# A change to a kernel

A Trainium2 kernel in raw Bass. Each change is traced through the code before it is run; then its result is given, and at the end why.

## The inputs

The reference program's inputs, by name, type and shape:

~~~text
x: float32 [6250, 96]
src: int32 [200000]
dst: int32 [200000]
edge_attr_96: float32 [200000, 96]
L0_gnn_W: float32 [96, 96]
L0_gnn_att_src: float32 [96]
L0_gnn_att_dst: float32 [96]
L0_gnn_bias: float32 [96]
L1_gnn_W_pre: float32 [96, 96]
L1_gnn_b_pre: float32 [96]
L1_gnn_W1: float32 [96, 96]
L1_gnn_b1: float32 [96]
L1_gnn_W2: float32 [96, 96]
L1_gnn_b2: float32 [96]
~~~

## The kernel

This version passes the check below. Parts that the changes do not touch are left out, as marked.

~~~python
from contextlib import ExitStack
import concourse.bass as bass
from concourse import mybir
FP32 = mybir.dt.float32
INT32 = mybir.dt.int32
ALU = mybir.AluOpType
ACT = mybir.ActivationFunctionType
AX = mybir.AxisListType
P = 128
TILES = 8
SLOTS = 5
RING = 3
WIN = 72
FAR = 2.0 ** 50
NEG = -1e30
SLOPE = 0.2
EPS = 1e-5
CB = 4
def gnn(nc, x, src, dst, edge_attr, w0, att_src, att_dst, bias0, w_pre, b_pre, w1, b1, w2, b2, out):
    N, D = x.shape
    E = src.shape[0]
    GE = P * TILES
    GROUPS = -(-E // GE)
    ROUNDS = (GROUPS - 1) // SLOTS
    LAST = GROUPS - 1
    LAST_P = (E - LAST * GE) // TILES
    assert LAST == ROUNDS * SLOTS and LAST_P * TILES == E - LAST * GE
    D1 = D + 1
    D2 = D + 2
    CN = CB * P
    CHUNKS = -(-N // CN)
    LAST_N = N - (CHUNKS - 1) * CN
    assert LAST_N <= P and CHUNKS % RING == 1
    FULL = N // P
    NP = CHUNKS * CN
    assert NP >= N + WIN
    TG = GROUPS // 2
    assert GROUPS == 2 * TG and TG <= P
    MAXW = -(-(N - 1) // WIN)
    BITS = N.bit_length()
    ctx = ExitStack()
    with ctx:
        def sb(name, shape, dt=FP32):
            return ctx.enter_context(nc.sbuf_tensor(name, shape, dt))
        def sem(name):
            return ctx.enter_context(nc.semaphore(name))
        def sems(name, n):
            return [sem(f"{name}{i}") for i in range(n)]
        table0 = nc.dram_tensor("table0", (N, D2), FP32, kind="Internal").ap()
        table1 = nc.dram_tensor("table1", (N, D), FP32, kind="Internal").ap()
        iota = sb("iota", [P, NP], mybir.dt.int16)
        adst = sb("adst", [P, NP])
        peak = sb("peak", [P, NP])
        acc = sb("acc", [D1, NP])
        x1 = sb("x1", [P, NP // P, D])
        src_i = sb("src_i", [P, SLOTS, TILES], INT32)
        dst_i = sb("dst_i", [P, SLOTS, TILES], INT32)
        rows = sb("rows", [P, SLOTS, TILES * D2])
        attr = sb("attr", [P, SLOTS, TILES * D])
        onehot = sb("onehot", [P, SLOTS, TILES * WIN])
        other = sb("other", [P, TILES * WIN])
        score = sb("score", [P, TILES * WIN])
        weight = sb("weight", [P, TILES * WIN])
        top = sb("top", [P, WIN])
        top_col = sb("top_col", [WIN, 1])
        top_diag = sb("top_diag", [WIN, WIN])
        cand = sb("cand", [P, WIN])
        newp = sb("newp", [P, WIN])
        drop = sb("drop", [D1, WIN])
        fade = sb("fade", [D1, WIN])
        fade_x = sb("fade_x", [D1, WIN])
        onehot_x = sb("onehot_x", [P, TILES * WIN])
        no_node = sb("no_node", [P, TILES], INT32)
        far_dst = sb("far_dst", [P, SLOTS, TILES])
        ident = sb("ident", [P, P])
        ones = sb("ones", [P, P])
        zeros = sb("zeros", [P, P])
        w0x = sb("w0x", [D1, D2])
        w0t = sb("w0t", [D, D])
        att = sb("att", [D, 2])
        w0att = sb("w0att", [D, 2])
        w0dst = sb("w0dst", [D, P])
        w0both = sb("w0both", [D, P])
        turn_b = sb("turn_b", [D1, D1])
        w_prex = sb("w_prex", [D1, D])
        w1s = sb("w1s", [D, D])
        w2s = sb("w2s", [D, D])
        b1s = sb("b1s", [D, 1])
        b2s = sb("b2s", [D, 1])
        xs = sb("xs", [P, RING, CB * D])
        colw = sb("colw", [D1, RING, CN])
        colv = sb("colv", [D1, RING, CN])
        zcol = sb("zcol", [P, RING, CN])
# ... lines 94 to 120 left out
        bank = [ctx.enter_context(nc.psum_tensor(f"bank{i}", [P, 512], FP32)) for i in range(8)]
# ... lines 122 to 136 left out
        s_v = sem("s_v")
# ... lines 138 to 178 left out
            def __init__(self, n):
                self.src = sems(f"e{n}_src", SLOTS)
                self.dst = sems(f"e{n}_dst", SLOTS)
                self.attr = sems(f"e{n}_attr", SLOTS)
                self.rows = sems(f"e{n}_rows", SLOTS)
                self.go = sem(f"e{n}_go")
                self.free = sem(f"e{n}_free")
                self.pad = sem(f"e{n}_pad")
                self.acc = sem(f"e{n}_acc")
                self.v = sem(f"e{n}_v")
        class Top:
            def __init__(self, n):
                self.top = sem(f"{n}_top")
                self.topt = sem(f"{n}_topt")
                self.away = sem(f"{n}_away")
                self.diag = sem(f"{n}_diag")
                self.topb = sem(f"{n}_topb")
                self.score = sem(f"{n}_score")
                self.w = sem(f"{n}_w")
        e0, e1 = Edge(0), Edge(1)
        t0, tx = Top("t0"), Top("tx")
        x0_acc, x1_acc = sem("x0_acc"), sem("x1_acc")
# ... lines 201 to 203 left out
        p_top, px_top = bank[0][0:WIN, 0:P], bank[3][0:WIN, 0:P]
        p_topb, px_topb = bank[1][:, 0:WIN], bank[4][:, 0:WIN]
        p_acc0, px_acc0 = bank[2][0:D1, 0:WIN], bank[5][0:D1, 0:WIN]
        p_node, p_node2 = bank[6], bank[7]
        p_acc1, px_acc1 = [bank[i][0:D, 0:WIN] for i in range(SLOTS)], bank[5][0:D, 0:WIN]
        assert SLOTS <= 5
        def by_tile(t):
            return t.rearrange("p (j n) -> p j n", j=TILES)
        def rows0(u):
            return rows[:, u, :].rearrange("p (j d) -> p j d", j=TILES)
        def rows1(u):
            return rows[:, u, 0:TILES * D].rearrange("p (j d) -> p j d", j=TILES)
        def over_tiles(t):
            return t[:, None, :].broadcast_to([P, TILES, WIN])
        def over_window(t):
            return t[:, :, None].broadcast_to([P, TILES, WIN])
        def by_block(t, w=D):
            return t[:, 0:CB * w].rearrange("p (b d) -> p b d", d=w)
        def columns(c):
            return bass.ds(c * CN, CN)
        def groups(eng, body, after_round=None):
            with eng.Fori(0, ROUNDS) as it:
                for u in range(SLOTS):
                    body(it * SLOTS + u, it, u)
                if after_round:
                    after_round(it)
            return body(LAST, ROUNDS, 0)
        chunk_regs = {}
        def due(eng, k, body):
            n = eng.value_load(due_tab[0:1, 0, bass.ds(k, 1)], min_val=0, max_val=CHUNKS - 1)
            with eng.If(n > 0):
                first = eng.value_load(due_tab[0:1, 1, bass.ds(k, 1)], min_val=0, max_val=CHUNKS - 2)
                if eng not in chunk_regs:
                    chunk_regs[eng] = eng.alloc_register("chunk")
                chunk_reg = chunk_regs[eng]
                eng.reg_mov(chunk_reg, first)
                with eng.Fori(0, n):
                    body(eng.snap(chunk_reg, min_val=0, max_val=CHUNKS - 2))
                    eng.reg_add(chunk_reg, chunk_reg, 1)
        def rest(eng, body):
            due(eng, ROUNDS, body)
            body(CHUNKS - 1, 1)
        def nodes(c, blocks):
            return bass.ds(c * CN, blocks * P)
        def chunks(eng, *stages, enter=None):
            most = max(lead for lead, _ in stages)
            rounds = (CHUNKS - most) // RING
            def peeled(t):
                for lead, body in stages:
                    if 0 <= t + lead < CHUNKS:
                        body(t + lead, (t + lead) % RING)
# ... lines 255 to 264 left out
        class Steps:
            def __init__(self, eng, s, base, most):
                self.eng, self.s, self.base, self.n, self.most = eng, s, base, 0, most
            def step(self, ins):
                self.n += 1
                assert self.n <= self.most
                ins.then_inc(self.s, 1)
            def wait(self, n=None):
                self.eng.wait_ge(self.s, self.base + (n or self.n))
            def link(self, ins):
                self.step(ins)
                self.wait()
            def done(self):
                assert self.n == self.most
        block = ctx.enter_context(nc.Block())
        @block.sync
        def _(sp):
# ... lines 282 to 290 left out
            sp.dma_start(w_prex[0:D, :], w_pre).then_inc(s_w, 16)
            sp.dma_start(w_prex[D:D1, :], b_pre.rearrange("(a d) -> a d", a=1)).then_inc(s_w, 16)
            sp.dma_start(w1s[:, :], w1).then_inc(s_w, 16)
            sp.dma_start(w2s[:, :], w2).then_inc(s_w, 16)
            sp.dma_start(b1s[:, :], b1.rearrange("(d a) -> d a", a=1)).then_inc(s_w, 16)
            sp.dma_start(b2s[:, :], b2.rearrange("(d a) -> d a", a=1)).then_inc(s_w, 16)
            sp.wait_ge(s_turn, 1)
            sp.dma_start(turn_b[D:D1, 0:D], bias0.rearrange("(a d) -> a d", a=1)).then_inc(s_bias, 16)
            def store_table():
                sp.sem_inc(a_free, RING)
# ... lines 301 to 311 left out
            def load_edges(e, attrs):
                def body(g, it, u):
                    n = LAST_P * TILES if g is LAST else GE
                    m = n // TILES
                    sp.wait_ge(e.free, g + 1)
                    sp.dma_start(src_i[0:m, u, :], src[bass.ds(g * GE, n)].rearrange("(p j) -> p j", j=TILES))\
                        .then_inc(e.src[u], 16)
# ... lines 319 to 329 left out
            groups(sp, load_edges(e0, False))
            sp.wait_ge(e0.free, GROUPS + SLOTS)
            groups(sp, load_edges(e1, True))
        @block.gpsimd
        def _(pool):
            pool.memset(ident[:, :], 0.0).then_inc(s_const, 1)
            pool.wait_ge(s_const, 1)
            pool.affine_select(out=ident[:, :], in_=ident[:, :], compare_op=ALU.not_equal, fill=1.0,
# ... lines 338 to 340 left out
            def gather(e, table, width):
                def body(g, it, u):
                    pool.wait_ge(e.src[u], 16 * (it + 1))
                    pool.sem_inc(e.go, 1)
                    for j in range(TILES):
                        pool.indirect_dma_start(rows[:, u, j * width:(j + 1) * width], None, table,
                                                bass.IndirectOffsetOnAxis(ap=src_i[:, u, j:j + 1], axis=0))\
                            .then_inc(e.rows[u], 16)
                return body
# ... lines 350 to 356 left out
        def _(act):
# ... lines 358 to 368 left out
            def turned(c, u):
                act.wait_ge(a_t, c + 1)
                act.activation(colw[0:D, u, :], bank[u][0:D, :], ACT.Copy).then_inc(a_tc, 1)
            def back_copied(c, u):
                act.wait_ge(a_h, c + 1)
                act.activation(acc[:, columns(c)], bank[3 + u][0:D1, :], ACT.Copy).then_inc(a_hc, 1)
            def columns0(c, u):
                act.wait_ge(a_col, c + 1)
                act.activation(adst[:, columns(c)], bank[u][:, :], ACT.Copy)
                act.activation(zcol[:, u, :], bank[3 + u][:, :], ACT.Copy, scale=SLOPE).then_inc(a_colc, 1)
# ... lines 379 to 381 left out
            def away(g, it, u):
                first = act.value_load(win_tab[0:1, 0, bass.ds(g, 1)], min_val=0, max_val=(MAXW + 1) << BITS)
                act.reg_alu(act_lo, first, (1 << BITS) - 1, ALU.bitwise_and)
                lo = act.snap(act_lo, min_val=0, max_val=N - 1)
                act.wait_ge(e0.dst[u], 16 * (it + 1))
                act.activation(far_dst[:, u, :], dst_i[:, u, :], ACT.Copy, scale=-FAR).then_inc(e0_far, 1)
                act.wait_ge(e0_far, g + 1)
                for j in range(TILES):
                    last = act.activation(by_tile(onehot[:, u, :])[:, j, :], iota[:, bass.ds(lo, WIN)], ACT.Square,
                                          scale=FAR, bias=far_dst[:, u, j:j + 1])
                last.then_inc(t0.away, 1)
            act_lo = act.alloc_register("window")
            def weights(g, it, u):
                if g is not LAST:
                    away(g + 1, it + (u + 1) // SLOTS, (u + 1) % SLOTS)
                act.wait_ge(t0.score, g + 1)
                act.activation(fade[:, :], drop[:, :], ACT.Exp)
                act.activation(weight[:, :], score[:, :], ACT.Exp).then_inc(t0.w, 1)
                further = act.value_load(win_tab[0:1, 1, bass.ds(g, 1)], min_val=0, max_val=MAXW)
                with act.If(further > 0):
                    before = act.value_load(win_tab[0:1, 2, bass.ds(g, 1)], min_val=0, max_val=GROUPS * MAXW)
                    with act.Fori(0, further) as k:
                        act.wait_ge(tx.score, before + k + 1)
                        act.activation(fade_x[:, :], drop[:, :], ACT.Exp)
                        act.activation(weight[:, :], score[:, :], ACT.Exp).then_inc(tx.w, 1)
            act.wait_ge(s_tab, 2)
            def middle(c, blocks=CB):
                act.wait_ge(m_rden, c + 1)
                for b in range(blocks):
                    last = act.activation(rowu[:, 0, b * D:(b + 1) * D], p_node[:, b * D1:b * D1 + D], ACT.Tanh,
                                          scale=rden[:, 0, b:b + 1])
                last.then_inc(m_th, 1)
                act.wait_ge(m_var, c + 1)
                act.activation(var[:, 1, 0:blocks], var[:, 0, 0:blocks], ACT.Sqrt).then_inc(m_dev, 1)
                act.wait_ge(m_x1t, c + 1)
                act.activation(colw[0:D, 0, 0:blocks * P], p_node2[0:D, 0:blocks * P], ACT.Copy).then_inc(m_colw, 1)
                act.wait_ge(m_h, c + 1)
                act.activation(rowt[:, 0, 0:blocks * D], p_node2[:, 0:blocks * D], ACT.Gelu).then_inc(m_g, 1)
                act.wait_ge(m_g, c + 1)
                store(table1, c, blocks).then_inc(m_st, 16)
                act.activation(x1[:, bass.ds(c * CB, blocks), :], by_block(xs[:, 0, :])[:, 0:blocks, :], ACT.Copy)\
                    .then_inc(m_kept, 1)
                act.wait_ge(m_st, 16 * (c + 1))
            def store(dram, c, blocks):
                if blocks == CB:
                    return act.dma_start(dram[bass.ds(c * CN, CN), :].rearrange("(b p) d -> p b d", p=P),
                                         by_block(rowt[:, 0, :]))
                return act.dma_start(dram[c * CN:N, :], rowt[0:LAST_N, 0, 0:D])
            away(0, 0, 0)
            groups(act, weights, lambda it: due(act, it, middle))
            rest(act, middle)
            def final(c, blocks=CB):
                act.wait_ge(f_y1, c + 1)
                act.activation(colw[0:D, 0, 0:blocks * P], p_node[0:D, 0:blocks * P], ACT.Gelu, bias=b1s[:, 0:1])\
                    .then_inc(f_g1, 1)
                act.wait_ge(f_y2, c + 1)
                act.activation(colv[0:D, 0, 0:blocks * P], p_node2[0:D, 0:blocks * P], ACT.Gelu, bias=b2s[:, 0:1])\
                    .then_inc(f_g2, 1)
                act.wait_ge(f_var, c + 1)
                act.activation(var[:, 1, 0:blocks], var[:, 0, 0:blocks], ACT.Sqrt).then_inc(f_dev, 1)
                act.wait_ge(f_o, c + 1)
                store(out, c, blocks).then_inc(f_st, 16)
                act.wait_ge(f_st, 16 * (c + 1))
            with act.Fori(0, ROUNDS) as it:
                due(act, it, final)
            rest(act, final)
        @block.tensor
        def _(pe):
            pe.wait_ge(s_w0, 16 * 3)
            pe.wait_ge(s_const, 4)
            pe.wait_ge(s_fill, 2)
            pe.transpose(bank[7][0:D, 0:D], w0x[0:D, 0:D], ident[0:D, 0:D]).then_inc(s_prep, 1)
            pe.wait_ge(s_prepc, 1)
            pe.matmul(bank[7][0:D, 128:130], w0t[:, :], att[:, :], start=True, stop=True).then_inc(s_prep, 1)
            pe.wait_ge(s_prepc, 2)
            def turn(c, u):
                pe.wait_ge(a_x, c + 1)
                for b in range(CB):
                    last = pe.transpose(bank[u][0:D, b * P:(b + 1) * P], xs[:, u, b * D:(b + 1) * D], ident[:, :])
                last.then_inc(a_t, 1)
            def project(c, u):
                pe.wait_ge(a_tc, c + 1)
                for b in range(CB):
                    last = pe.matmul(bank[3 + u][:, b * D2:(b + 1) * D2], colw[:, u, b * P:(b + 1) * P], w0x[:, :],
                                     start=True, stop=True)
                last.then_inc(a_row, 1)
            def turn_back(c, u):
                pe.wait_ge(a_rowc, c + 1)
                for b in range(CB):
                    last = pe.transpose(bank[3 + u][0:D1, b * P:(b + 1) * P],
                                        rowt[:, u, b * D2:b * D2 + D1], ident[:, :])
                last.then_inc(a_h, 1)
            chunks(pe, (2, turn), (1, project), (0, turn_back))
            pe.wait_ge(s_tab0, 1)
            for k in range(2):
                pe.matmul(bank[7][0:1, k * TG:(k + 1) * TG], low[:, k:k + 1], ident[0:TG, 0:TG], start=True, stop=True)
                last = pe.matmul(bank[7][0:1, GROUPS + k * TG:GROUPS + (k + 1) * TG], extra[:, k:k + 1],
                                 ident[0:TG, 0:TG], start=True, stop=True)
            last.then_inc(s_line, 1)
            def by_column(c, u):
                xt = peak[0:D, columns(c)]
                pe.wait_ge(a_peak, c + 1)
                pe.matmul(bank[u][:, :], w0dst[:, :], xt, start=True, stop=True)
                pe.matmul(bank[3 + u][:, :], w0both[:, :], xt, start=True, stop=True).then_inc(a_col, 1)
            pe.wait_ge(a_hc, CHUNKS)
            pe.wait_ge(a_keep, CHUNKS)
            chunks(pe, (0, by_column))
            pe.wait_ge(a_peak, CHUNKS + RING)
            pe.matmul(p_acc0, zeros[:, 0:D1], zeros[:, 0:WIN], start=True, stop=True).then_inc(e0.acc, 1)
            pe.wait_ge(s_tab, 2)
            def window0(t, top, topb, total, n, u, counted):
                pe.wait_ge(t.top, n)
                pe.transpose(top, peaks[:, :], ident[:, :]).then_inc(t.topt, 1)
                pe.wait_ge(t.diag, n)
                pe.matmul(topb, ones[0:WIN, :], top_diag[:, :], start=True, stop=True).then_inc(t.topb, 1)
                pe.wait_ge(t.w, n)
                for j in range(TILES):
                    last = pe.matmul(total, rows0(u)[:, j, 0:D1], by_tile(weight[:, :])[:, j, :],
                                     start=j == 0, stop=j == TILES - 1)
                last.then_inc(counted, 1)
            def attend(g, it, u):
                window0(t0, p_top, p_topb, p_acc0, g + 1, u, e0.acc)
                further = pe.value_load(win_tab[0:1, 1, bass.ds(g, 1)], min_val=0, max_val=MAXW)
                with pe.If(further > 0):
                    before = pe.value_load(win_tab[0:1, 2, bass.ds(g, 1)], min_val=0, max_val=GROUPS * MAXW)
                    with pe.Fori(0, further) as k:
                        window0(tx, px_top, px_topb, px_acc0, before + k + 1, u, x0_acc)
            peaks = top
            def middle(c, blocks=CB):
                pe.wait_ge(m_col, c + 1)
                for b in range(blocks):
                    last = pe.matmul(p_node[:, b * D1:(b + 1) * D1], colv[:, 0, b * P:(b + 1) * P], turn_b[:, :],
                                     start=True, stop=True)
                last.then_inc(m_t, 1)
                pe.wait_ge(m_x1, c + 1)
                for b in range(blocks):
                    last = pe.transpose(p_node2[0:D, b * P:(b + 1) * P], xs[:, 0, b * D:(b + 1) * D], ident[:, :])
                last.then_inc(m_x1t, 1)
                pe.wait_ge(m_colw, c + 1)
                for b in range(blocks):
                    last = pe.matmul(p_node2[:, b * D:(b + 1) * D], colw[:, 0, b * P:(b + 1) * P], w_prex[:, :],
                                     start=True, stop=True)
                last.then_inc(m_h, 1)
            pe.wait_ge(s_w, 16 * 6)
            pe.wait_ge(s_bias, 16)
            groups(pe, attend, lambda it: due(pe, it, middle))
            rest(pe, middle)
            pe.matmul(p_acc1[SLOTS - 1], zeros[:, 0:D], zeros[:, 0:WIN], start=True, stop=True).then_inc(e1.acc, 1)
            def window1(total, hot, u, counted):
                for j in range(TILES):
                    last = pe.matmul(total, rows1(u)[:, j, :], by_tile(hot)[:, j, :],
                                     start=j == 0, stop=j == TILES - 1)
                last.then_inc(counted, 1)
            def gather_sum(g, it, u):
                pe.wait_ge(e1_hot, g + 1)
                pe.wait_ge(e1_msg, g + 1)
                window1(p_acc1[u], onehot[:, u, :], u, e1.acc)
                further = pe.value_load(win_tab[0:1, 1, bass.ds(g, 1)], min_val=0, max_val=MAXW)
                with pe.If(further > 0):
                    before = pe.value_load(win_tab[0:1, 2, bass.ds(g, 1)], min_val=0, max_val=GROUPS * MAXW)
                    with pe.Fori(0, further) as k:
                        pe.wait_ge(x1_hot, before + k + 1)
                        window1(px_acc1, onehot_x[:, :], u, x1_acc)
            def final(c, blocks=CB):
                pe.wait_ge(f_go, c + 1)
                pe.matmul(p_node[0:D, 0:blocks * P], w1s[:, :], acc[0:D, nodes(c, blocks)], start=True, stop=True)\
                    .then_inc(f_y1, 1)
                pe.wait_ge(f_g1, c + 1)
                pe.matmul(p_node2[0:D, 0:blocks * P], w2s[:, :], colw[0:D, 0, 0:blocks * P], start=True, stop=True)\
                    .then_inc(f_y2, 1)
                pe.wait_ge(f_s, c + 1)
                for b in range(blocks):
                    last = pe.transpose(p_node[:, b * D:(b + 1) * D], colv[0:D, 0, b * P:(b + 1) * P],
                                        ident[0:D, 0:D])
                last.then_inc(f_t, 1)
            groups(pe, gather_sum, lambda it: due(pe, it, final))
            rest(pe, final)
        @block.vector
        def _(v):
            v.sem_inc(e0.free, SLOTS - 1)
            v.sem_inc(e1.free, SLOTS - 1)
            v.memset(x1[:, N // P:NP // P, :], 0.0).then_inc(s_fill, 1)
            v.memset(ones[:, :], 1.0)
            v.memset(run[:, :], 1.0)
            v.memset(zeros[:, :], 0.0)
            v.memset(no_node[:, :], -1)
            v.memset(fade[:, :], 1.0)
            v.memset(colw[D:D1, :, :], 1.0)
            v.memset(w0x[D:D1, :], 0.0).then_inc(s_v, 1)
            v.wait_ge(s_v, 1)
            v.memset(w0x[D:D1, D:D1], 1.0)
            v.memset(w0x[0:D, D:D1], 0.0).then_inc(s_fill, 1)
            v.wait_ge(s_const, 2)
            v.tensor_copy(turn_b[:, :], ident[0:D1, 0:D1]).then_inc(s_turn, 1)
            v.wait_ge(s_prep, 1)
            v.tensor_copy(w0t[:, :], bank[7][0:D, 0:D]).then_inc(s_prepc, 1)
            v.wait_ge(s_prep, 2)
            v.tensor_copy(w0x[0:D, D1:D2], bank[7][0:D, 128:129])
            v.tensor_copy(w0att[:, :], bank[7][0:D, 128:130]).then_inc(s_v, 1)
            v.wait_ge(s_v, 2)
            v.tensor_scalar(w0dst[:, :], ones[0:D, :], w0att[:, 1:2], None, ALU.mult)
            v.tensor_scalar(w0both[:, :], ones[0:D, :], w0att[:, 0:1], w0att[:, 1:2], ALU.mult, ALU.add)\
                .then_inc(s_prepc, 1)
            v.wait_ge(s_xa, 16)
            def stage(c, u):
                v.tensor_copy(by_block(xs[:, u, :]), x1[:, bass.ds(c * CB, CB), :]).then_inc(a_x, 1)
            def keep_turned(c, u):
                v.wait_ge(a_tc, c + 1)
                v.tensor_copy(peak[0:D, columns(c)], colw[0:D, u, :]).then_inc(a_keep, 1)
            def copy_out(c, u):
                v.wait_ge(a_row, c + 1)
                v.wait_ge(a_free, c + 1)
                v.tensor_copy(rowt[:, u, :], bank[3 + u][:, 0:CB * D2]).then_inc(a_rowc, 1)
            chunks(v, (2, stage), (1, keep_turned), (0, copy_out), enter=lambda: v.wait_ge(s_xb, 32))
            v.sem_inc(a_peak, RING)
            v.wait_ge(s_dsts, 64)
            v.wait_ge(s_const, 4)
            v.tensor_reduce(low[:, :], dsts[:, :, :], AX.X, ALU.min)
            v.tensor_reduce(high[:, :], dsts[:, :, :], AX.X, ALU.max).then_inc(s_v, 1)
            v.wait_ge(s_v, 3)
            v.tensor_tensor(high[:, :], high[:, :], low[:, :], ALU.subtract).then_inc(s_v, 1)
            v.wait_ge(s_v, 4)
            v.tensor_tensor(more[:, :, :], high[:, :, None].broadcast_to([TG, 2, MAXW]),
                            steps_i[:, None, :].broadcast_to([TG, 2, MAXW]), ALU.is_ge).then_inc(s_v, 1)
            v.wait_ge(s_v, 5)
            v.tensor_reduce(extra[:, :], more[:, :, :], AX.X, ALU.add).then_inc(s_tab0, 1)
            v.wait_ge(s_line, 1)
            v.tensor_copy(line[:, :, :].rearrange("p a g -> p (a g)"), bank[7][0:1, 0:2 * GROUPS]).then_inc(s_v, 1)
            v.wait_ge(s_v, 6)
            v.tensor_copy(win_tab[:, 1, :], line[:, 1, :])
            v.scalar_tensor_tensor(win_tab[:, 0, :], line[:, 1, :], float(1 << BITS), line[:, 0, :], ALU.mult, ALU.add)
            v.tensor_tensor_scan(upto[:, :], run[:, :], line[:, 1, :], 0.0, ALU.mult, ALU.add).then_inc(s_v, 1)
            v.wait_ge(s_v, 7)
            v.tensor_tensor(win_tab[:, 2, :], upto[:, :], line[:, 1, :], ALU.subtract).then_inc(s_tab, 1)
            v.tensor_tensor(begun, line[:, 0, None, :].broadcast_to([1, CHUNKS - 1, GROUPS]),
                            iota[0:1, CN:CHUNKS * CN:CN][:, :, None].broadcast_to([1, CHUNKS - 1, GROUPS]),
                            ALU.is_lt).then_inc(s_v, 1)
            v.wait_ge(s_v, 8)
            v.tensor_tensor(begun, begun, iota[0:1, 1:GROUPS + 1][:, None, :].broadcast_to([1, CHUNKS - 1, GROUPS]),
                            ALU.mult).then_inc(s_v, 1)
            v.wait_ge(s_v, 9)
            v.tensor_reduce(since[:, :], begun, AX.X, ALU.max).then_inc(s_v, 1)
            v.wait_ge(s_v, 10)
            v.tensor_tensor(ready[:, :, :], since[:, None, :].broadcast_to([1, ROUNDS + 1, CHUNKS - 1]),
                            iota[0:1, SLOTS - 1:GROUPS + SLOTS - 1:SLOTS][:, :, None]
                            .broadcast_to([1, ROUNDS + 1, CHUNKS - 1]), ALU.is_le).then_inc(s_v, 1)
            v.wait_ge(s_v, 11)
            v.tensor_reduce(ready_n[:, :], ready[:, :, :], AX.X, ALU.add).then_inc(s_v, 1)
            v.memset(due_tab[:, 1, 0:1], 0)
            v.wait_ge(s_v, 12)
            v.tensor_copy(due_tab[:, 0, 0:1], ready_n[:, 0:1])
            v.tensor_tensor(due_tab[:, 0, 1:ROUNDS + 1], ready_n[:, 1:ROUNDS + 1], ready_n[:, 0:ROUNDS],
                            ALU.subtract)
            v.tensor_copy(due_tab[:, 1, 1:ROUNDS + 1], ready_n[:, 0:ROUNDS]).then_inc(s_tab, 1)
            v.wait_ge(s_tab, 2)
            def peaks(c, u):
                v.wait_ge(a_colc, c + 1)
                v.tensor_tensor(peak[:, columns(c)], bank[3 + u][:, :], zcol[:, u, :], ALU.max).then_inc(a_peak, 1)
            chunks(v, (0, peaks))
            v.wait_ge(a_peak, CHUNKS + RING)
# ... lines 642 to 644 left out
            at_reg = v.alloc_register("at_window")
            def load_window(g):
                return v.value_load(win_tab[0:1, 0, bass.ds(g, 1)], min_val=0, max_val=(MAXW + 1) << BITS)
            def set_window(before, now):
                v.reg_mov(prev_reg, before)
                v.reg_alu(lo_reg, now, (1 << BITS) - 1, ALU.bitwise_and)
                v.reg_alu(further_reg, now, BITS, ALU.logical_shift_right)
            def window():
                return (v.snap(lo_reg, min_val=0, max_val=N - 1), v.snap(further_reg, min_val=0, max_val=MAXW),
                        v.snap(prev_reg, min_val=0, max_val=N - 1))
            def scores(st, lo, u):
                st.link(v.tensor_tensor(by_tile(other[:, :]), over_window(dst_i[:, u, :]),
                                        over_tiles(iota[:, bass.ds(lo, WIN)]), ALU.not_equal))
                st.link(v.scalar_tensor_tensor(by_tile(other[:, :]), by_tile(other[:, :]), NEG,
                                               over_window(rows0(u)[:, :, D1]), ALU.mult, ALU.add))
            def largest(t):
                v.tensor_reduce(top[:, :], other[:, :].rearrange("p (j n) -> p n j", j=TILES), AX.X, ALU.max)\
                    .then_inc(t.top, 1)
            def shift(st, lo):
                st.step(v.tensor_tensor(by_tile(score[:, :]), by_tile(other[:, :]),
                                        over_tiles(adst[:, bass.ds(lo, WIN)]), ALU.add))
            def new_peak(st, t, n, lo, p_top_, p_topb_, between=None, ahead=None):
                here = bass.ds(lo, WIN)
                v.wait_ge(t.topt, n)
                st.step(v.tensor_reduce(top_col[:, :], p_top_, AX.X, ALU.max))
                column = st.n
                if between:
                    between()
                st.wait(column)
                v.tensor_scalar(top_diag[:, :], ident[0:WIN, 0:WIN], top_col[:, 0:1], None, ALU.mult)\
                    .then_inc(t.diag, 1)
                v.scalar_tensor_tensor(score[:, :], score[:, :], SLOPE, score[:, :], ALU.mult, ALU.max)
                v.wait_ge(t.topb, n)
                st.link(v.tensor_tensor(cand[:, :], p_topb_, adst[:, here], ALU.add))
                st.link(v.scalar_tensor_tensor(cand[:, :], cand[:, :], SLOPE, cand[:, :], ALU.mult, ALU.max))
                st.link(v.tensor_tensor(newp[:, :], cand[:, :], peak[:, here], ALU.max))
                st.step(v.tensor_tensor(drop[:, :], peak[0:D1, here], newp[0:D1, :], ALU.subtract))
                v.tensor_tensor(by_tile(score[:, :]), by_tile(score[:, :]), over_tiles(newp[:, :]), ALU.subtract)\
                    .then_inc(t.score, 1)
                got = ahead() if ahead else None
                st.wait()
                st.step(v.tensor_tensor(peak[:, here], cand[:, :], peak[:, here], ALU.max))
                return got
            STEPS0 = 9
            STEPSX = 11
            def attend(g, it, u):
                lo, further, prev = window()
                st = Steps(v, e0.v, g * STEPS0, STEPS0)
                v.wait_ge(t0.away, g + 1)
                v.wait_ge(e0.rows[u], 16 * TILES * (it + 1))
                st.link(v.scalar_tensor_tensor(by_tile(other[:, :]), by_tile(onehot[:, u, :]), -1.0,
                                               over_window(rows0(u)[:, :, D1]), ALU.mult, ALU.add))
                largest(t0)
                before_here = bass.ds(prev, WIN)
                v.wait_ge(e0.acc, g + 1)
                shift(st, lo)
                st.step(v.tensor_tensor(acc[:, before_here], acc[:, before_here], fade[:, :], ALU.mult))
                faded = st.n
                def add_before():
                    st.wait(faded)
                    v.tensor_tensor(acc[:, before_here], acc[:, before_here], p_acc0, ALU.add).then_inc(e0.free, 1)
                after = new_peak(st, t0, g + 1, lo, p_top, p_topb, add_before,
                                 None if g is LAST else lambda: load_window(g + 1))
                st.done()
                with v.If(further > 0):
                    before = v.value_load(win_tab[0:1, 2, bass.ds(g, 1)], min_val=0, max_val=GROUPS * MAXW)
                    v.reg_mov(at_reg, lo)
                    with v.Fori(0, further) as k:
                        v.wait_ge(e0.acc, g + 2)
                        v.reg_add(at_reg, at_reg, WIN)
                        at = v.snap(at_reg, min_val=0, max_val=N - 1)
                        n = v.snap(before + k, min_val=0, max_val=GROUPS * MAXW)
                        sx = Steps(v, x0_v, n * STEPSX, STEPSX)
                        scores(sx, at, u)
                        largest(tx)
                        shift(sx, at)
                        new_peak(sx, tx, n + 1, at, px_top, px_topb)
                        v.wait_ge(x0_acc, n + 1)
                        sx.link(v.tensor_tensor(acc[:, bass.ds(at, WIN)], acc[:, bass.ds(at, WIN)], fade_x[:, :], ALU.mult))
                        sx.link(v.tensor_tensor(acc[:, bass.ds(at, WIN)], acc[:, bass.ds(at, WIN)], px_acc0, ALU.add))
                        sx.done()
                if g is not LAST:
                    set_window(lo, after)
                return lo
            def normed(st, y, blocks, made, rooted, n, to, given):
                for b in range(blocks):
                    last = v.bn_stats(bst[:, b, :], y[:, b, :])
                st.link(last)
                v.sem_inc(s_mark, 1)
                for b in range(blocks):
                    last = v.bn_aggr(mv[:, 0, 2 * b:2 * b + 2], bst[:, b, :])
                st.link(last)
                here = slice(0, blocks)
                v.tensor_scalar(var[:, 0, here], mv[:, 0, :].rearrange("p (b k) -> p b k", k=2)[:, here, 1], EPS, None,
                                ALU.add).then_inc(made, 1)
                v.wait_ge(rooted, n)
                st.link(v.reciprocal(rstd[:, 0, here], var[:, 1, here]))
# ... lines 742 to 746 left out
                for b in range(blocks):
                    last = v.tensor_scalar(to[:, b, :], y[:, b, :], mv[:, 0, 2 * b:2 * b + 1], rstd[:, 0, b:b + 1],
                                           ALU.subtract, ALU.mult)
                last.then_inc(given, 1)
            def middle(c, blocks=CB):
                st = Steps(v, m_v, c * 8, 8)
                v.tensor_copy(colv[:, 0, 0:blocks * P], acc[:, nodes(c, blocks)]).then_inc(m_col, 1)
                v.wait_ge(m_t, c + 1)
                st.link(v.tensor_scalar(den[:, 0, 0:blocks], by_block(p_node[:, :], D1)[:, 0:blocks, D], 1e-16, None,
                                        ALU.add))
                v.reciprocal(rden[:, 0, 0:blocks], den[:, 0, 0:blocks]).then_inc(m_rden, 1)
                v.wait_ge(m_th, c + 1)
                y = by_block(rowu[:, 0, :])[:, 0:blocks, :]
                st.link(v.tensor_tensor(y, y, x1[:, bass.ds(c * CB, blocks), :], ALU.add))
                normed(st, y, blocks, m_var, m_dev, c + 1, by_block(xs[:, 0, :]), m_x1)
                v.wait_ge(m_colw, c + 1)
                v.sem_inc(s_mark, 1)
                v.tensor_copy(acc[0:D, nodes(c, blocks)], colw[0:D, 0, 0:blocks * P]).then_inc(m_kc, 1)
                v.wait_ge(m_kc, c + 1)
                st.done()
            def middle_due(it):
                v.wait_ge(e0.free, it * SLOTS + 2 * SLOTS - 1)
                due(v, it, middle)
            set_window(0, load_window(0))
            prev = groups(v, attend, middle_due)
            v.wait_ge(e0.acc, GROUPS + 1)
            v.tensor_tensor(acc[:, bass.ds(prev, WIN)], acc[:, bass.ds(prev, WIN)], fade[:, :], ALU.mult).then_inc(s_v, 1)
            v.wait_ge(s_v, 13)
            v.tensor_tensor(acc[:, bass.ds(prev, WIN)], acc[:, bass.ds(prev, WIN)], p_acc0, ALU.add).then_inc(e0.free, 1)
            v.wait_ge(e0.free, GROUPS + SLOTS)
            rest(v, middle)
            v.wait_ge(m_kc, CHUNKS)
            def message(g, it, u):
                lo, further, prev = window()
                v.wait_ge(e1.dst[u], 16 * (it + 1))
                v.tensor_tensor(by_tile(onehot[:, u, :]), over_window(dst_i[:, u, :]),
                                over_tiles(iota[:, bass.ds(lo, WIN)]), ALU.is_equal).then_inc(e1_hot, 1)
                v.wait_ge(e1.rows[u], 16 * TILES * (it + 1))
                v.wait_ge(e1.attr[u], 16 * (it + 1))
                v.tensor_tensor(rows[:, u, 0:TILES * D], rows[:, u, 0:TILES * D], attr[:, u, :], ALU.mult)\
                    .then_inc(e1_msg, 1)
                v.wait_ge(e1.free, g + SLOTS - 1)
                v.wait_ge(e1.acc, g + 1)
                here = bass.ds(prev, WIN)
                v.tensor_tensor(acc[0:D, here], acc[0:D, here], p_acc1[(u - 1) % SLOTS], ALU.add).then_inc(e1.free, 1)
                after = None if g is LAST else load_window(g + 1)
                with v.If(further > 0):
                    before = v.value_load(win_tab[0:1, 2, bass.ds(g, 1)], min_val=0, max_val=GROUPS * MAXW)
                    v.reg_mov(at_reg, lo)
                    with v.Fori(0, further) as k:
                        v.reg_add(at_reg, at_reg, WIN)
                        at = v.snap(at_reg, min_val=0, max_val=N - 1)
                        v.tensor_tensor(by_tile(onehot_x[:, :]), over_window(dst_i[:, u, :]),
                                        over_tiles(iota[:, bass.ds(at, WIN)]), ALU.is_equal).then_inc(x1_hot, 1)
                        v.wait_ge(x1_acc, before + k + 1)
                        v.wait_ge(e1.free, g + SLOTS)
                        v.tensor_tensor(acc[0:D, bass.ds(at, WIN)], acc[0:D, bass.ds(at, WIN)], px_acc1, ALU.add)\
                            .then_inc(x1_v, 1)
                        v.wait_ge(x1_v, before + k + 1)
                if g is not LAST:
                    set_window(lo, after)
                return lo
            def final(c, blocks=CB):
# ... lines 810 to 812 left out
                v.tensor_tensor(colv[0:D, 0, 0:blocks * P], colv[0:D, 0, 0:blocks * P], acc[0:D, nodes(c, blocks)],
                                ALU.add).then_inc(f_s, 1)
                v.wait_ge(f_t, c + 1)
                y = by_block(rowu[:, 0, :])[:, 0:blocks, :]
# ... lines 817 to 821 left out
            def final_due(it):
                v.wait_ge(e1.free, it * SLOTS + 2 * SLOTS - 1)
                due(v, it, final)
            set_window(0, load_window(0))
            prev = groups(v, message, final_due)
            v.wait_ge(e1.acc, GROUPS + 1)
            v.wait_ge(e1.free, GROUPS + SLOTS - 1)
            v.tensor_tensor(acc[0:D, bass.ds(prev, WIN)], acc[0:D, bass.ds(prev, WIN)], p_acc1[0], ALU.add)\
                .then_inc(e1.free, 1)
            v.wait_ge(e1.free, GROUPS + SLOTS)
            rest(v, final)
_INS = ['x', 'src', 'dst', 'edge_attr_96', 'L0_gnn_W', 'L0_gnn_att_src', 'L0_gnn_att_dst', 'L0_gnn_bias',
        'L1_gnn_W_pre', 'L1_gnn_b_pre', 'L1_gnn_W1', 'L1_gnn_b1', 'L1_gnn_W2', 'L1_gnn_b2']
def kernel(**inputs):
# ... lines 836 to 841 left out
    for name in _INS:
        a = _np.ascontiguousarray(inputs[name])
        arrays[f"in_{name}_dram"] = a
        args.append(nc.dram_tensor(f"in_{name}_dram", a.shape, _mybir.dt.from_np(a.dtype), kind="ExternalInput").ap())
    shape = inputs['x'].shape
    args.append(nc.dram_tensor("out_0_dram", shape, _mybir.dt.float32, kind="ExternalOutput").ap())
# ... lines 848 to 851 left out
~~~

## The check

Each version is built for the chip and then run in the instruction-level simulator with its race detector on. The run must end, and the outputs must be finite and agree with the reference within bounds. A version can fail by a data race, a semaphore race, a deadlock, NaN or inf, wrong values, a read of memory that it has not written, or a refusal by the build. The simulator fills memory that was never written with NaN and refuses most reads of bytes that still belong to an earlier tile.

## Change 1, to the kernel above

~~~diff
--- before.py
+++ after.py
@@ -60,14 +60,13 @@
         onehot = sb("onehot", [P, SLOTS, TILES * WIN])
         other = sb("other", [P, TILES * WIN])
         score = sb("score", [P, TILES * WIN])
-        weight = sb("weight", [P, TILES * WIN])
         top = sb("top", [P, WIN])
         top_col = sb("top_col", [WIN, 1])
         top_diag = sb("top_diag", [WIN, WIN])
         cand = sb("cand", [P, WIN])
         newp = sb("newp", [P, WIN])
         drop = sb("drop", [D1, WIN])
-        fade = sb("fade", [D1, WIN])
+        fade = sb("fade", [D1, SLOTS, WIN])
         fade_x = sb("fade_x", [D1, WIN])
         onehot_x = sb("onehot_x", [P, TILES * WIN])
         no_node = sb("no_node", [P, TILES], INT32)
@@ -395,15 +394,15 @@
                 if g is not LAST:
                     away(g + 1, it + (u + 1) // SLOTS, (u + 1) % SLOTS)
                 act.wait_ge(t0.score, g + 1)
-                act.activation(fade[:, :], drop[:, :], ACT.Exp)
-                act.activation(weight[:, :], score[:, :], ACT.Exp).then_inc(t0.w, 1)
+                act.activation(fade[:, u, :], drop[:, :], ACT.Exp)
+                act.activation(onehot[:, u, :], score[:, :], ACT.Exp).then_inc(t0.w, 1)
                 further = act.value_load(win_tab[0:1, 1, bass.ds(g, 1)], min_val=0, max_val=MAXW)
                 with act.If(further > 0):
                     before = act.value_load(win_tab[0:1, 2, bass.ds(g, 1)], min_val=0, max_val=GROUPS * MAXW)
                     with act.Fori(0, further) as k:
                         act.wait_ge(tx.score, before + k + 1)
                         act.activation(fade_x[:, :], drop[:, :], ACT.Exp)
-                        act.activation(weight[:, :], score[:, :], ACT.Exp).then_inc(tx.w, 1)
+                        act.activation(onehot_x[:, :], score[:, :], ACT.Exp).then_inc(tx.w, 1)
             act.wait_ge(s_tab, 2)
             def middle(c, blocks=CB):
                 act.wait_ge(m_rden, c + 1)
@@ -427,6 +426,7 @@
                     return act.dma_start(dram[bass.ds(c * CN, CN), :].rearrange("(b p) d -> p b d", p=P),
                                          by_block(rowt[:, 0, :]))
                 return act.dma_start(dram[c * CN:N, :], rowt[0:LAST_N, 0, 0:D])
+            act.sem_inc(t0.w, 1)
             away(0, 0, 0)
             groups(act, weights, lambda it: due(act, it, middle))
             rest(act, middle)
@@ -489,24 +489,31 @@
             pe.wait_ge(a_peak, CHUNKS + RING)
             pe.matmul(p_acc0, zeros[:, 0:D1], zeros[:, 0:WIN], start=True, stop=True).then_inc(e0.acc, 1)
             pe.wait_ge(s_tab, 2)
-            def window0(t, top, topb, total, n, u, counted):
+            def spread_top(t, top_t, topb, n):
                 pe.wait_ge(t.top, n)
-                pe.transpose(top, peaks[:, :], ident[:, :]).then_inc(t.topt, 1)
+                pe.transpose(top_t, top[:, :], ident[:, :]).then_inc(t.topt, 1)
                 pe.wait_ge(t.diag, n)
                 pe.matmul(topb, ones[0:WIN, :], top_diag[:, :], start=True, stop=True).then_inc(t.topb, 1)
-                pe.wait_ge(t.w, n)
+            def window_sum(total, weights, u, counted):
                 for j in range(TILES):
-                    last = pe.matmul(total, rows0(u)[:, j, 0:D1], by_tile(weight[:, :])[:, j, :],
+                    last = pe.matmul(total, rows0(u)[:, j, 0:D1], by_tile(weights)[:, j, :],
                                      start=j == 0, stop=j == TILES - 1)
                 last.then_inc(counted, 1)
             def attend(g, it, u):
-                window0(t0, p_top, p_topb, p_acc0, g + 1, u, e0.acc)
                 further = pe.value_load(win_tab[0:1, 1, bass.ds(g, 1)], min_val=0, max_val=MAXW)
                 with pe.If(further > 0):
                     before = pe.value_load(win_tab[0:1, 2, bass.ds(g, 1)], min_val=0, max_val=GROUPS * MAXW)
                     with pe.Fori(0, further) as k:
-                        window0(tx, px_top, px_topb, px_acc0, before + k + 1, u, x0_acc)
-            peaks = top
+                        spread_top(tx, px_top, px_topb, before + k + 1)
+                        pe.wait_ge(tx.w, before + k + 1)
+                        window_sum(px_acc0, onehot_x[:, :], u, x0_acc)
+                if g is not LAST:
+                    if u == SLOTS - 1:
+                        due(pe, it, middle)
+                    spread_top(t0, p_top, p_topb, g + 2)
+                pe.wait_ge(t0.w, g + 2)
+                pe.wait_ge(e0.free, g + SLOTS)
+                window_sum(p_acc0, onehot[:, u, :], u, e0.acc)
             def middle(c, blocks=CB):
                 pe.wait_ge(m_col, c + 1)
                 for b in range(blocks):
@@ -524,7 +531,8 @@
                 last.then_inc(m_h, 1)
             pe.wait_ge(s_w, 16 * 6)
             pe.wait_ge(s_bias, 16)
-            groups(pe, attend, lambda it: due(pe, it, middle))
+            spread_top(t0, p_top, p_topb, 1)
+            groups(pe, attend)
             rest(pe, middle)
             pe.matmul(p_acc1[SLOTS - 1], zeros[:, 0:D], zeros[:, 0:WIN], start=True, stop=True).then_inc(e1.acc, 1)
             def window1(total, hot, u, counted):
@@ -565,7 +573,7 @@
             v.memset(run[:, :], 1.0)
             v.memset(zeros[:, :], 0.0)
             v.memset(no_node[:, :], -1)
-            v.memset(fade[:, :], 1.0)
+            v.memset(fade[:, :, :], 1.0)
             v.memset(colw[D:D1, :, :], 1.0)
             v.memset(w0x[D:D1, :], 0.0).then_inc(s_v, 1)
             v.wait_ge(s_v, 1)
@@ -663,14 +671,10 @@
             def shift(st, lo):
                 st.step(v.tensor_tensor(by_tile(score[:, :]), by_tile(other[:, :]),
                                         over_tiles(adst[:, bass.ds(lo, WIN)]), ALU.add))
-            def new_peak(st, t, n, lo, p_top_, p_topb_, between=None, ahead=None):
+            def new_peak(st, t, n, lo, p_top_, p_topb_, ahead=None):
                 here = bass.ds(lo, WIN)
                 v.wait_ge(t.topt, n)
-                st.step(v.tensor_reduce(top_col[:, :], p_top_, AX.X, ALU.max))
-                column = st.n
-                if between:
-                    between()
-                st.wait(column)
+                st.link(v.tensor_reduce(top_col[:, :], p_top_, AX.X, ALU.max))
                 v.tensor_scalar(top_diag[:, :], ident[0:WIN, 0:WIN], top_col[:, 0:1], None, ALU.mult)\
                     .then_inc(t.diag, 1)
                 v.scalar_tensor_tensor(score[:, :], score[:, :], SLOPE, score[:, :], ALU.mult, ALU.max)
@@ -695,22 +699,19 @@
                 st.link(v.scalar_tensor_tensor(by_tile(other[:, :]), by_tile(onehot[:, u, :]), -1.0,
                                                over_window(rows0(u)[:, :, D1]), ALU.mult, ALU.add))
                 largest(t0)
+                v.wait_ge(t0.w, g + 1)
+                shift(st, lo)
+                after = new_peak(st, t0, g + 1, lo, p_top, p_topb, None if g is LAST else lambda: load_window(g + 1))
                 before_here = bass.ds(prev, WIN)
+                st.link(v.tensor_tensor(acc[:, before_here], acc[:, before_here], fade[:, (u - 1) % SLOTS, :], ALU.mult))
                 v.wait_ge(e0.acc, g + 1)
-                shift(st, lo)
-                st.step(v.tensor_tensor(acc[:, before_here], acc[:, before_here], fade[:, :], ALU.mult))
-                faded = st.n
-                def add_before():
-                    st.wait(faded)
-                    v.tensor_tensor(acc[:, before_here], acc[:, before_here], p_acc0, ALU.add).then_inc(e0.free, 1)
-                after = new_peak(st, t0, g + 1, lo, p_top, p_topb, add_before,
-                                 None if g is LAST else lambda: load_window(g + 1))
+                v.tensor_tensor(acc[:, before_here], acc[:, before_here], p_acc0, ALU.add).then_inc(e0.free, 1)
                 st.done()
                 with v.If(further > 0):
                     before = v.value_load(win_tab[0:1, 2, bass.ds(g, 1)], min_val=0, max_val=GROUPS * MAXW)
                     v.reg_mov(at_reg, lo)
                     with v.Fori(0, further) as k:
-                        v.wait_ge(e0.acc, g + 2)
+                        v.wait_ge(t0.w, g + 2)
                         v.reg_add(at_reg, at_reg, WIN)
                         at = v.snap(at_reg, min_val=0, max_val=N - 1)
                         n = v.snap(before + k, min_val=0, max_val=GROUPS * MAXW)
@@ -770,7 +771,7 @@
             set_window(0, load_window(0))
             prev = groups(v, attend, middle_due)
             v.wait_ge(e0.acc, GROUPS + 1)
-            v.tensor_tensor(acc[:, bass.ds(prev, WIN)], acc[:, bass.ds(prev, WIN)], fade[:, :], ALU.mult).then_inc(s_v, 1)
+            v.tensor_tensor(acc[:, bass.ds(prev, WIN)], acc[:, bass.ds(prev, WIN)], fade[:, 0, :], ALU.mult).then_inc(s_v, 1)
             v.wait_ge(s_v, 13)
             v.tensor_tensor(acc[:, bass.ds(prev, WIN)], acc[:, bass.ds(prev, WIN)], p_acc0, ALU.add).then_inc(e0.free, 1)
             v.wait_ge(e0.free, GROUPS + SLOTS)
~~~

### Trace

1. Hunks in order.
- Allocations: `weight` goes (8*72*4 = 2304 bytes per partition); `fade` becomes `[D1, SLOTS, WIN]` (288 to 1440 bytes). Net 1152 bytes fewer.
- Scalar `weights`: exps now go to `fade[:, u, :]`, `onehot[:, u, :]` and, for further windows, `onehot_x`.
- Scalar: `act.sem_inc(t0.w, 1)` before `away(0, 0, 0)`.
- Tensor: `window0` splits into `spread_top` (banks 0/1 or 3/4) and `window_sum` (bank 2 or 5). `attend(g)` does the further windows of g, `due` at u = 4, the top of g+1, then the sum of g behind `t0.w` and `e0.free`.
- Tensor: `spread_top(..., 1)` before the loop; `groups` without `after_round`.
- Vector: memset of all of `fade`; `new_peak` loses `between`.
- Vector `attend`: waits `t0.w >= g+1` before `shift`; fade and add move after `new_peak`. The further loop waits `t0.w >= g+2`; the final multiply reads `fade[:, 0, :]`.

2. Names. `weight` appears in no printed line after the change. Inside `spread_top` the parameter is `top_t`, so `top[:, :]` is the SBUF tensor. The tensor block's `middle` is defined below `attend` but before `groups(pe, attend)` calls it. The vector block keeps its own `peaks`, unaffected. Lines left out could still name `weight`; none printed does.

3. Values of `t0.w`. The start gives 1, and `weights(g)` raises it to g+2. Vector at g = 0 waits for 1, met by `sem_inc`; the exp of group 0 cannot come sooner, since it waits on `t0.score >= 1`, which vector gives after that wait. At g = 7 vector waits for 8, the end of `weights(6)`; tensor's sum of 7 waits for 9, the end of `weights(7)`. All increments come from one queue in order, and no wait can be met by the wrong one.

4. Step count. `attend`: other 1, shift 2, top_col 3, cand 4 and 5, newp 6, drop 7, peak 8, acc times fade 9, so `STEPS0 = 9` holds. Further window: scores 2, shift 3, top_col 4, cand 5 and 6, newp 7, drop 8, peak 9, two acc links 11 = `STEPSX`. Is `score` complete before the slope operation? The link on top_col waits for count 3, which includes shift. The peak update still follows `st.wait()` on drop, and the link at 9 also covers the peak write.

5. Can the pipeline lock? First trip: tensor has given `e0.acc` = 1 with zeros and enters `spread_top(..., 1)`. Vector gives `t0.top` 1, sees `t0.w` 1, gets `topt`, gives `diag`, gets `topb`, gives `t0.score` 1, multiplies, passes `e0.acc >= 1`, adds zeros; `e0.free` goes from 4 to 5. Tensor in `attend(0)` runs any further windows, then waits for `t0.top >= 2`. Vector reaches that in `attend(1)` needing `t0.away >= 2`, which scalar gives at the head of `weights(0)`, before its wait on score. After the `diag` of group 1, tensor waits `t0.w >= 2` and `e0.free >= 5`, both met, and sums group 0 to `e0.acc` 2, which vector's add in `attend(1)` wants. No cycle.

6. Middle trip with u = 4, g = 9, it = 1. Vector ends `attend(9)` with `e0.free` = 5+9 = 14; `middle_due` asks 1*5+9 = 14. Vector then runs the chunks before `largest` of group 10. Tensor in `attend(9)` runs further windows, then `due(pe, it, middle)`, then the top of 10. Scalar runs `weights(9)`, further windows, then its `due`. The three orders agree. The sum of 9 still waits in both versions at this point: vector adds it in `attend(10)`, as the old `add_before` did, so the chunks' readiness is unchanged.

7. Further windows of g. Vector waits `t0.w >= g+2`, so `drop` and `score` of g have been read by scalar. That exp needs no tensor work of the same group's sum. Tensor reaches `spread_top(tx, ...)` first in `attend(g)`, after the sum of g-1, which vector's add required anyway. Scalar writes `onehot_x`, tensor waits `tx.w`, and vector waits `x0_acc >= n+1` before the next `score`. Hence the next scalar write of `onehot_x` follows the tensor's read. Closed by `v.wait_ge(x0_acc, n + 1)`.

8. Does `onehot[:, u, :]` get overwritten too early? Scalar `away(g)` fills it, vector reads it in a linked operation, and scalar overwrites it only after `t0.score >= g+1`. Tensor reads it in the sum of g behind `t0.w >= g+2`. The next writer is `away(g+5)`, behind `e0.dst[u]`. The printed source load for g+5 waits `e0.free >= g+6`, reached by the add in `attend(g+1)`, which waited `e0.acc >= g+2`: the sum of g. The destination load is in left-out lines of the same `load_edges` body, and the verdict takes it to follow that wait. The same chain covers `rows[:, u]`. For layer 1, vector's `is_equal` write comes after `v.wait_ge(e0.acc, GROUPS + 1)`.

9. PSUM bank 2. Would the sum of g start while vector reads the sum of g-1? `pe.wait_ge(e0.free, g + SLOTS)`: for g = 6 it needs 11, and `attend(6)`'s add brings 5+6 = 11. That add reads the sum of 5, so tensor starts after it. Banks 0 and 1: the next transpose waits the next `t.top`, and the next spread waits `t.diag`; vector's reads are linked before those. Each sum starts with `start=j == 0`, and bank 2 has no other open group.

10. `fade` slots. Group 0 reads slot (0-1)%5 = 4, filled with ones by the memset, whose successor's `s_v` was waited on. Group 6 reads slot 0, written by `weights(5)`, complete by `t0.w >= 7`. Slot u is rewritten by `weights(g+5)`, after `t0.score >= g+6`, later than the linked read in `attend(g+1)`. The last multiply reads slot 0 for LAST at u = 0, and `e0.acc >= GROUPS+1` implies `t0.w >= GROUPS+1`.

11. The moved add has no link of its own. Is the same-engine read-after-write open? The Trainium skill's VectorE page says its drain does not make such a read safe. Next group: many linked waits lie before the next multiply. Further window: the `sx` links lie before its `acc` access. After LAST: the add is followed at once by the final multiply over a window that may overlap. Its wait is `e0.acc >= GROUPS+1`; tensor gives that only after `e0.free >= LAST + SLOTS`, exactly the increment carried by the LAST add. `middle_due` also waits on `e0.free`. Closed.

12. Values and ends. Multiply by fade of g-1, add the sum of g-1, then further windows of g: the old order on `acc`. `e0.free` ends at 4 + GROUPS + 1, as the wait for `GROUPS + SLOTS` asks. The operands are fp32 SBUF of matching 576- or 72-column shapes, legal for scalar writes and tensor reads.

13. Weighing: no fault was found. The riskiest new access is the tensor engine's late read of `onehot[:, u, :]`, held by `sp.wait_ge(e.free, g + 1)` through the add's wait on `e0.acc`; next is the unlinked last add, held by `pe.wait_ge(e0.free, g + SLOTS)`. What remains is the left-out lines. The forecast is a pass.

Verdict before the run: it passes the check (chance of passing: 88 in 100).

### Result

The version passed the check.

## Why change 1 passed

A near version failed with a data race:

~~~text
PsumBankConflict: PSUM bank conflict (core 0): PE WRITE(bank2) and the earlier DVE READ(bank2) both use PSUM bank 2, partitions 0-31, and nothing orders them: the earlier instruction is DVE instruction #3095 and engine PE is only synchronized with DVE instructions through #3092.
Prior Instruction I-4020 : DVE TensorTensor wait:S[e0_acc]>=196 out=[dt.float32@acc_set:R[DVE_tmp_4016][[6656, 97], [1, 72]]] in=[dt.float32@acc_set:R[DVE_tmp_4016][[6656, 97], [1, 72]], dt.float32@bank2_set:[[512, 97], [1, 72]]] op=AluOpType.add  update:S[e0_free]++1
[cut]
~~~

From that version to this one:

~~~diff
--- before.py
+++ after.py
@@ -513,4 +513,5 @@
                     spread_top(t0, p_top, p_topb, g + 2)
                 pe.wait_ge(t0.w, g + 2)
+                pe.wait_ge(e0.free, g + SLOTS)
                 window_sum(p_acc0, onehot[:, u, :], u, e0.acc)
             def middle(c, blocks=CB):
~~~

The place most likely to break was PSUM bank 2, the single accumulator `p_acc0`. In the old order, `add_before()` read bank 2 before vector issued the score subtraction, so tensor's wait on `t.w` covered that read. The change moves the add after `new_peak`. Then `pe.wait_ge(t0.w, g + 2)` covers vector only up to the subtraction that raises `t0.score`; the peak update, the fade multiply and the add come later.

For an ordinary group, `spread_top(t0, p_top, p_topb, g + 2)` also waits for the next `t0.top`, issued after the add. `if g is not LAST` skips this for the last group, leaving only `t0.w` when that group has no further window.

The near version's message fits exactly. DVE #3095 is the add, with wait 196 = g + 1, so g = 195. That is likely LAST. PE is synchronized through #3092, the subtraction, three instructions earlier.

The added `pe.wait_ge(e0.free, g + SLOTS)` waits for that add's own increment: 4 + (g + 1) = g + 5. It cannot lock, because all the tensor work that the add needs, the top of g and the sum of g-1 included, is issued before this wait. The rule, a PE write and a DVE read of one bank must be ordered, comes from the message and from the Trainium skill's PSUM page, which calls such a collision a hardware error. The near version on a chip: not run.

The trace in hindsight. Step 9 decided it: it names bank 2 and the `e0.free` wait, with correct counts (6 + 5 = 11). Step 11 adds the LAST count. Step 9's trial group, 6, is not where the wait is indispensable: there `spread_top` for group 7 waits on a `t0.top` issued after the add. Neither step says that LAST skips this cover for bank 2, and step 13, which ranks the `onehot` read first, does not name bank 2. Step 8 rested on left-out lines for the destination load; the pass settles that doubt, and step 11's ordering on `acc`, for the simulator only.

To carry over. When a read of a single PSUM accumulator is moved after the increment that used to cover it, check which instruction the writer's waits still reach, above all in a peeled last trip that skips some of those waits.
